# A change to a kernel

A Trainium2 kernel in raw Bass. Each change is traced through the code before it is run; then its result is given, and at the end why.

## The inputs

From the reference program:

~~~python
kernel_name = 'mk_xattn_ffn_d1_seqx_r4_ae64a7'
~~~

The reference program's inputs, by name, type and shape:

~~~text
x: float32 [4, 512, 512]
ctx_1024: float32 [4, 512, 256]
L0_xattn_in_proj_w: float32 [512, 256]
L0_xattn_conv_w: float32 [512, 1, 4]
L0_xattn_conv_b: float32 [512]
L0_xattn_x_proj_w: float32 [48, 512]
L0_xattn_dt_proj_w: float32 [512, 16]
L0_xattn_dt_proj_b: float32 [512]
L0_xattn_A_log: float32 [512, 16]
L0_xattn_D: float32 [512]
L0_ffn_factors: float32 [8, 512, 512]
L0_ffn_bias: float32 [512]
~~~

## The kernel

This version passes the check below. Parts that the changes do not touch are left out, as marked.

~~~python
from contextlib import ExitStack
import concourse.bass as bass
from concourse import mybir
ALU = mybir.AluOpType
ACT = mybir.ActivationFunctionType
F32 = mybir.dt.float32
U32 = mybir.dt.uint32
P = 128
BATCH, L, DM = 4, 512, 256
DI, N, TAPS, RANK = 512, 16, 4, 16
KB = DI // P
CB = DM // P
FR = 8
PAIRS = N // 2
STEPS = BATCH * KB
EPS = 1e-5
H_RING = 4
BC_ROW = 32
POLY_BELOW = 2.0 ** -7
SQ_SCALE = 3.0 ** -0.5
def build(nc, x, ctxT, w_inT, channel, x_projT, dt_wT, factors, bias, out):
    bc_dram = nc.dram_tensor("bc_scratch", (BATCH, 2 * N, L), F32, kind="Internal").ap()
    with ExitStack() as ctx:
        def sb(name, shape, dt=F32):
            return ctx.enter_context(nc.sbuf_tensor(name, shape, dt))
        def ps(name, shape):
            return ctx.enter_context(nc.psum_tensor(name, shape, F32))
        def sem(name):
            return ctx.enter_context(nc.semaphore(name))
        ident = sb("ident", [P, P])
        diag_d = sb("diag_d", [P, KB, P])
        ones_row = sb("ones_row", [P, P])
        bias_row = sb("bias_row", [P, DI])
        w_in = sb("w_in", [P, CB, DI])
        chan = sb("chan", [P, KB, TAPS + 2 + N])
        cw = chan[:, :, 0:TAPS]
# ... lines 37 to 43 stand in the diff
        ctx_sb = sb("ctx_sb", [P, CB, L])
        x1 = sb("x1", [P, BATCH * KB * DI])
        b_rep = sb("b_rep", [P, PAIRS, 2, L])
# ... lines 47 to 53 stand in the diff
        gt = sb("gt", [P, 2, L])
        g_stat = sb("g_stat", [P, 6])
        g_mv = sb("g_mv", [P, 2])
        g_r = sb("g_r", [P, 6])
# ... lines 58 to 64 stand in the diff
        h = sb("h", [P, H_RING, 2, L])
        yg = sb("yg", [P, L])
        xn = sb("xn", [P, DI])
        xnT = sb("xnT", [P, KB, P])
        t_stat = sb("t_stat", [P, 6])
        t_mv = sb("t_mv", [P, 2])
        t_r = sb("t_r", [P, 6])
# ... lines 72 to 80 stand in the diff
        x_landed = sem("x_landed")
        ident_zero = sem("ident_zero")
# ... lines 83 to 89 left out
        f_scaled = sem("f_scaled")
        in_mm = sem("in_mm")
        tap = sem("tap")
        conv = sem("conv")
        u_abs, u_exp, u_ln, u_arg, u_sig, u_done = (sem(f"u_{n}") for n in ("abs", "exp", "ln", "arg", "sig", "done"))
# ... lines 95 to 98 left out
        bc_evac = sem("bc_evac")
        dtl_evac = sem("dtl_evac")
        bc_stored = sem("bc_stored")
        b_landed = [sem(f"b_landed{j}") for j in range(PAIRS)]
        c_landed = [sem(f"c_landed{j}") for j in range(PAIRS)]
        d_mm, d_abs, d_exp, d_ln, d_sq, d_poly, d_mask, d_sel, d_dt, d_dtu = (
            sem(f"d_{n}") for n in ("mm", "abs", "exp", "ln", "sq", "poly", "mask", "sel", "dt", "dtu"))
        y_init = sem("y_init")
# ... lines 107 to 111 left out
        gated = sem("gated")
        y_turned = sem("y_turned")
        x1_added = sem("x1_added")
# ... lines 115 to 117 left out
        def x1_block(b, k):
            return x1[:, bass.ds(b * (KB * DI) + k * DI, DI)]
        def x1_columns(b, k):
            return x1[:, bass.ds(b * (KB * DI), KB * DI)].rearrange("p (t d) -> p t d", t=KB)[:, :, k * P:(k + 1) * P]
        block = ctx.enter_context(nc.Block())
        @block.sync
        def _(sp):
# ... lines 125 to 131 stand in the diff
            sp.dma_start(x1[:, 0:KB * DI].rearrange("p (t d) -> p t d", t=KB),
                         x[0].rearrange("(t p) d -> p t d", p=P)).then_inc(x_landed, 16)
            sp.wait_ge(in_mm, KB)
            sp.wait_ge(ctx_landed, 16)
            sp.dma_start(ctx_sb[:], ctxT[:, 1, :].rearrange("(c p) l -> p c l", p=P)).then_inc(ctx_landed, 16)
            def spread_bc(b):
                sp.wait_ge(bc_evac, b + 1)
                sp.dma_start(bc_dram[bass.ds(b, 1)].rearrange("b n l -> (b n) l"),
                             bc[BC_ROW:BC_ROW + 2 * N, :]).then_inc(bc_stored, 16)
# ... lines 141 to 151 stand in the diff
                                 ).then_inc(c_landed[j], 16)
            def store(b, k):
# ... lines 154 to 199 stand in the diff
                    tr = pe.transpose(work1[:, t * P:(t + 1) * P], yg[:, t * P:(t + 1) * P], ident[:])
                tr.then_inc(y_turned, 1)
            def turn_xn(t):
                pe.wait_ge(t_xn, t + 1)
                for k in range(KB):
                    tr = pe.transpose(work1[:, k * P:(k + 1) * P], xn[:, k * P:(k + 1) * P], ident[:])
                tr.then_inc(t_turned, 1)
            def last_layer(t):
                pe.wait_ge(t_xnT, t + 1)
# ... lines 209 to 275 stand in the diff
            dt_proj(0)
# ... lines 277 to 289 stand in the diff
                if t == STEPS - KB:
                    pe.wait_ge(x1_added, STEPS)
                else:
                    pe.wait_ge(t_final, t)
                turn_xn(t)
                last_layer(t)
        @block.scalar
# ... lines 297 to 303 stand in the diff
            def u_abs_(n, k):
                act.wait_ge(conv, n * 3 + 3)
                act.activation(ut[:, k % 2, :], acc[:, k % 2, :], ACT.Abs).then_inc(u_abs, 1)
            def u_exp_(n, k):
                act.wait_ge(u_abs, n + 1)
                act.activation(ut[:, k % 2, :], ut[:, k % 2, :], ACT.Exp, scale=-1.0).then_inc(u_exp, 1)
            def u_ln_(n, k):
                act.wait_ge(u_exp, n + 1)
                act.activation(ut[:, k % 2, :], ut[:, k % 2, :], ACT.Ln, bias=1.0).then_inc(u_ln, 1)
            def u_sig_(n, k):
                act.wait_ge(u_arg, n + 1)
                act.activation(ut[:, k % 2, :], ut[:, k % 2, :], ACT.Exp).then_inc(u_sig, 1)
            def g_lnv_(n):
                act.wait_ge(g_aggr, n + 1)
                act.activation(g_r[:, 0:1], g_mv[:, 1:2], ACT.Ln, bias=eps_col).then_inc(g_lnv, 1)
            def g_expv_(n):
                act.wait_ge(g_lnv, n + 1)
                act.activation(g_r[:, 1:2], g_r[:, 0:1], ACT.Exp, scale=-0.5).then_inc(g_expv, 1)
            def g_zn_(b, k, n):
                act.wait_ge(g_newton, n * 4 + 4)
                act.activation(gate[:, k, :], x1_block(b, k), ACT.Identity, bias=g_r[:, 5:6],
# ... lines 325 to 331 stand in the diff
                act.wait_ge(g_abs, n + 1)
                act.activation(gt[:, k % 2, :], gt[:, k % 2, :], ACT.Exp, scale=-1.0).then_inc(g_exp, 1)
            def g_ln_(n, k):
                act.wait_ge(g_exp, n + 1)
                act.activation(gt[:, k % 2, :], gt[:, k % 2, :], ACT.Ln, bias=1.0).then_inc(g_ln, 1)
            def g_sig_(n, k):
                act.wait_ge(g_arg, n + 1)
# ... lines 339 to 355 stand in the diff
            def d_ln_(n):
                act.wait_ge(d_exp, n + 1)
                act.activation(l_dt[:], e_dt[:], ACT.Ln, bias=1.0).then_inc(d_ln, 1)
            def d_sq_(n):
                act.activation(q_dt[:], e_dt[:], ACT.Square, scale=SQ_SCALE, bias=sq_col).then_inc(d_sq, 1)
            def t_lnv_(t):
                act.wait_ge(t_aggr, t + 1)
                act.activation(t_r[:, 0:1], t_mv[:, 1:2], ACT.Ln, bias=eps_col).then_inc(t_lnv, 1)
            def t_expv_(t):
                act.wait_ge(t_lnv, t + 1)
# ... lines 366 to 457 stand in the diff
                conv_tap(banks[k], k, k)
                u_abs_(k, k)
                u_exp_(k, k)
                u_ln_(k, k)
                u_sig_(k, k)
            x_evac(0)
            d_abs_(0)
            d_exp_(0)
            d_ln_(0)
            d_sq_(0)
            act.activation(a_neg[:], a_log, ACT.Exp).then_inc(a_exp, 1)
            act.wait_ge(a_exp, 1)
            act.activation(a_neg[:], a_neg[:], ACT.Copy, scale=-1.0).then_inc(a_ready, 1)
            act.wait_ge(x_landed, 16)
            for k in range(KB - 1):
                g_lnv_(k)
                g_expv_(k)
                g_zn_(0, k, k)
                g_abs_(k, k)
# ... lines 477 to 487 stand in the diff
                t_expv_(t)
                t_xn_(BATCH - 1, k, t)
                t_xnT_(t)
        @block.vector
        def _(dve):
            def conv_rest(bank, n, k):
                for i in range(1, TAPS):
                    if i == 1:
                        dve.wait_ge(tap, n + 1)
                    else:
                        dve.wait_ge(conv, n * 3 + i - 1)
                    dve.scalar_tensor_tensor(out=acc[:, k % 2, i:L], in0=bank[:, 0:L - i],
                                             scalar=cw[:, k, TAPS - 1 - i:TAPS - i], in1=acc[:, k % 2, i:L],
                                             op0=ALU.mult, op1=ALU.add).then_inc(conv, 1)
            def u_arg_(n, k):
                dve.wait_ge(u_ln, n + 1)
# ... lines 504 to 510 stand in the diff
                dve.bn_aggr(g_mv[:], g_stat[:]).then_inc(g_aggr, 1)
            def refine(r, mv, done, n):
                dve.scalar_tensor_tensor(out=r[:, 2:3], in0=mv[:, 1:2], scalar=EPS, in1=r[:, 1:2],
                                         op0=ALU.add, op1=ALU.mult).then_inc(done, 1)
                dve.wait_ge(done, n * 4 + 1)
                dve.scalar_tensor_tensor(out=r[:, 3:4], in0=r[:, 2:3], scalar=-0.5, in1=r[:, 1:2],
                                         op0=ALU.mult, op1=ALU.mult).then_inc(done, 1)
                dve.wait_ge(done, n * 4 + 2)
                dve.scalar_tensor_tensor(out=r[:, 4:5], in0=r[:, 3:4], scalar=1.5, in1=r[:, 1:2],
                                         op0=ALU.add, op1=ALU.mult).then_inc(done, 1)
                dve.wait_ge(done, n * 4 + 3)
                dve.scalar_tensor_tensor(out=r[:, 5:6], in0=mv[:, 0:1], scalar=-1.0, in1=r[:, 4:5],
                                         op0=ALU.mult, op1=ALU.mult).then_inc(done, 1)
# ... lines 524 to 526 left out
            def g_arg_(n, k):
                dve.wait_ge(g_ln, n + 1)
                dve.scalar_tensor_tensor(out=gt[:, k % 2, :], in0=gate[:, k, :], scalar=0.0, in1=gt[:, k % 2, :],
                                         op0=ALU.min, op1=ALU.subtract).then_inc(g_arg, 1)
            def softplus(n, k):
                dve.wait_ge(d_exp, n + 1)
                dve.tensor_scalar(m_dt[:], e_dt[:], POLY_BELOW, None, ALU.is_ge).then_inc(d_mask, 1)
                dve.wait_ge(d_sq, n + 1)
                dve.scalar_tensor_tensor(out=q_dt[:], in0=q_dt[:], scalar=13.0 / 16.0, in1=e_dt[:],
                                         op0=ALU.add, op1=ALU.mult).then_inc(d_poly, 1)
                dve.wait_ge(d_ln, n + 1)
                dve.wait_ge(d_mask, n + 1)
# ... lines 539 to 553 stand in the diff
                                       dbu[:, j % 2].rearrange("p i l -> p (i l)"), 0.0, ALU.mult, ALU.add
                                       ).then_inc(scanned, 1)
            def times_c(b, s, j):
# ... lines 557 to 576 stand in the diff
                dve.bn_aggr(t_mv[:], t_stat[:]).then_inc(t_aggr, 1)
            def t_refine(t):
                dve.wait_ge(t_expv, t + 1)
                refine(t_r, t_mv, t_newton, t)
# ... lines 581 to 637 stand in the diff
            dve.wait_ge(ident_ready, 1)
            dve.wait_ge(ch_landed, 16)
            for k in range(KB):
                dve.tensor_scalar(diag_d[:, k, :], ident[:], dsk[:, k:k + 1], None, ALU.mult).then_inc(diag_ready, 1)
            softplus(0, 0)
            dve.wait_ge(x_landed, 16)
            for k in range(KB - 1):
# ... lines 645 to 655 stand in the diff
                t_refine(t)
                t_final_(BATCH - 1, k, t)
        @block.gpsimd
# ... lines 659 to 675 stand in the diff
            def load_factor(r):
                src = factors[r].rearrange("(k p) e -> p k e", p=P)
                if r == 0:
                    pool.dma_start(fsum[:], src).then_inc(f_landed, 16)
# ... lines 680 to 699 stand in the diff
                               pattern=[[-1, P]], channel_multiplier=1).then_inc(ident_ready, 1)
            for k in range(KB):
                u_times(k, k)
# ... lines 703 to 711 stand in the diff
    from concourse.bass_utils import run_bass_kernel_spmd
    a = {n: np.asarray(v) for n, v in inputs.items()}
    f32 = np.float32
    xp = np.zeros((DI, BC_ROW + 2 * N), f32)
    xp[:, 0:RANK] = a["L0_xattn_x_proj_w"].T[:, 0:RANK]
    xp[:, BC_ROW:] = a["L0_xattn_x_proj_w"].T[:, RANK:]
    arrays = {
        "x": a["x"],
        "ctxT": a["ctx_1024"].transpose(2, 0, 1),
        "w_inT": a["L0_xattn_in_proj_w"].T,
        "channel": np.concatenate([a["L0_xattn_conv_w"].reshape(DI, TAPS), a["L0_xattn_conv_b"][:, None],
                                   a["L0_xattn_D"][:, None], a["L0_xattn_A_log"]], axis=1),
        "x_projT": xp,
        "dt_wT": np.concatenate([a["L0_xattn_dt_proj_w"].T, a["L0_xattn_dt_proj_b"][None]]),
        "factors": a["L0_ffn_factors"],
        "bias": a["L0_ffn_bias"].reshape(1, DI),
# ... lines 728 to 732 left out
    out = nc.dram_tensor("out", (BATCH, L, DI), F32, kind="ExternalOutput").ap()
# ... lines 734 to 736 left out
~~~

## The check

Each version is built for the chip and then run in the instruction-level simulator with its race detector on. The run must end, and the outputs must be finite and agree with the reference within bounds. A version can fail by a data race, a semaphore race, a deadlock, NaN or inf, wrong values, a read of memory that it has not written, or a refusal by the build. The simulator fills memory that was never written with NaN and refuses most reads of bytes that still belong to an earlier tile.

## Change 1, to the kernel above

~~~diff
--- before.py
+++ after.py
@@ -37,7 +37,7 @@
         cb = chan[:, :, TAPS]
         dsk = chan[:, :, TAPS + 1]
         a_log = chan[:, :, TAPS + 2:]
-        w_x = sb("w_x", [P, KB, P])
+        w_x = sb("w_x", [P, KB, 2 * N + BC_ROW])
         w_dt = sb("w_dt", [P, DI])
         a_neg = sb("a_neg", [P, KB, N])
         fsum = sb("fsum", [P, KB, DI])
@@ -47,7 +47,7 @@
         c_rep = sb("c_rep", [P, PAIRS, 2, L])
         bc = sb("bc", [2 * N + BC_ROW, L])
         dt_low = sb("dt_low", [P, L])
-        u = sb("u", [P, KB, L])
+        u = sb("u", [P, 2, KB, L])
         acc = sb("acc", [P, 2, L])
         ut = sb("ut", [P, 2, L])
         gate = sb("gate", [P, KB, L])
@@ -58,7 +58,7 @@
         e_dt = sb("e_dt", [P, L])
         l_dt = sb("l_dt", [P, L])
         q_dt = sb("q_dt", [P, L])
-        m_dt = sb("m_dt", [P, L], U32)
+        m_dt = sb("m_dt", [P, L], mybir.dt.uint8)
         dt = sb("dt", [P, 2, L])
         dtu = sb("dtu", [P, 2, L])
         dbu = sb("dbu", [P, 2, 2, L])
@@ -72,9 +72,10 @@
         cols = sb("cols", [P, 2])
         eps_col, sq_col = cols[:, 0:1], cols[:, 1:2]
         dA = ps("dA", [P, 2, 2, L])
-        y = [ps(f"y{i}", [P, L]) for i in range(2)]
+        y = ps("y", [P, L])
         work0 = ps("work0", [P, L])
         work1 = ps("work1", [P, L])
+        work2 = ps("work2", [P, L])
         w_in_landed, w_x_landed, w_dt_landed, bias_landed, ch_landed = (
             sem(f"{n}_landed") for n in ("w_in", "w_x", "w_dt", "bias", "ch"))
         ctx_landed = sem("ctx_landed")
@@ -125,7 +126,7 @@
             sp.dma_start(ctx_sb[:], ctxT[:, 0, :].rearrange("(c p) l -> p c l", p=P)).then_inc(ctx_landed, 16)
             sp.dma_start(w_in[:], w_inT.rearrange("(c p) e -> p c e", p=P)).then_inc(w_in_landed, 16)
             sp.dma_start(chan[:], channel.rearrange("(k p) t -> p k t", p=P)).then_inc(ch_landed, 16)
-            sp.dma_start(w_x[:, :, 0:2 * N + BC_ROW], x_projT.rearrange("(k p) e -> p k e", p=P)).then_inc(w_x_landed, 16)
+            sp.dma_start(w_x[:], x_projT.rearrange("(k p) e -> p k e", p=P)).then_inc(w_x_landed, 16)
             sp.wait_ge(pads_ready, 1)
             sp.dma_start(w_dt[0:RANK + 1, :], dt_wT).then_inc(w_dt_landed, 16)
             sp.dma_start(bias_row[0:1, :], bias).then_inc(bias_landed, 16)
@@ -141,11 +142,11 @@
                 sp.wait_ge(bc_stored, (b + 1) * 16)
                 rows = bc_dram[bass.ds(b, 1)].rearrange("b n l -> b (n l)")
                 for j in range(PAIRS):
-                    if not (isinstance(b, int) and b == 0):
+                    if b > 0:
                         sp.wait_ge(mulb, b * (KB * PAIRS) - PAIRS + j + 1)
                     sp.dma_start(b_rep[:, j].rearrange("p i l -> p (i l)"),
                                  rows[:, 2 * j * L:(2 * j + 2) * L].to_broadcast([P, 2 * L])).then_inc(b_landed[j], 16)
-                    if not (isinstance(b, int) and b == 0):
+                    if b > 0:
                         sp.wait_ge(mulc, b * (KB * PAIRS) - PAIRS + j + 1)
                     sp.dma_start(c_rep[:, j].rearrange("p i l -> p (i l)"),
                                  rows[:, (N + 2 * j) * L:(N + 2 * j + 2) * L].to_broadcast([P, 2 * L])
@@ -154,46 +155,46 @@
                 sp.wait_ge(t_final, b * KB + k + 1)
                 sp.dma_start(out[bass.ds(b, 1), k * P:(k + 1) * P, :].rearrange("b p d -> (b p) d"),
                              x1_block(b, k)).then_inc(out_stored, 16)
-            def batch(b, first, last, more_ctx):
-                if not last:
+            spread_bc(0)
+            for b in range(BATCH):
+                if b + 1 < BATCH:
                     sp.wait_ge(x_landed, (b + 1) * 16)
-                    sp.dma_start(x1[:, bass.ds((b + 1) * (KB * DI), KB * DI)].rearrange("p (t d) -> p t d", t=KB),
-                                 x[bass.ds(b + 1, 1)].rearrange("b (t p) d -> p (b t) d", p=P)).then_inc(x_landed, 16)
-                if not first:
-                    for k in range(KB - 1):
-                        store(b - 1, k)
-                if not last:
-                    if more_ctx:
-                        sp.wait_ge(in_mm, (b + 2) * KB)
-                        sp.wait_ge(ctx_landed, (b + 2) * 16)
-                        sp.dma_start(ctx_sb[:], ctxT[:, bass.ds(b + 2, 1), :].rearrange("(c p) b l -> p c (b l)", p=P)
-                                     ).then_inc(ctx_landed, 16)
+                    sp.dma_start(x1[:, (b + 1) * KB * DI:(b + 2) * KB * DI].rearrange("p (t d) -> p t d", t=KB),
+                                 x[b + 1].rearrange("(t p) d -> p t d", p=P)).then_inc(x_landed, 16)
+                if b >= 2:
+                    store(b - 2, KB - 1)
+                if b >= 1:
+                    store(b - 1, 0)
+                if b + 2 < BATCH:
+                    sp.wait_ge(in_mm, (b + 2) * KB)
+                    sp.wait_ge(ctx_landed, (b + 2) * 16)
+                    sp.dma_start(ctx_sb[:], ctxT[:, b + 2, :].rearrange("(c p) l -> p c l", p=P)
+                                 ).then_inc(ctx_landed, 16)
+                if b >= 1:
+                    store(b - 1, 1)
+                if b + 1 < BATCH:
                     spread_bc(b + 1)
-                if not first:
-                    store(b - 1, KB - 1)
-            spread_bc(0)
-            batch(0, True, False, True)
-            batch(1, False, False, True)
-            batch(2, False, False, False)
-            batch(3, False, True, False)
+                if b >= 1:
+                    store(b - 1, 2)
+            store(BATCH - 2, KB - 1)
             for k in range(KB):
                 store(BATCH - 1, k)
             sp.wait_ge(out_stored, STEPS * 16)
         @block.tensor
         def _(pe):
-            def in_proj(bank, s, k):
+            def in_proj(bank, k):
                 for c in range(CB):
                     mm = pe.matmul(bank[:], w_in[:, c, k * P:(k + 1) * P], ctx_sb[:, c, :],
                                    start=(c == 0), stop=(c == CB - 1))
                 mm.then_inc(in_mm, 1)
-            def x_proj(ks):
+            def x_proj(ub, ks):
                 for k in ks:
-                    mm = pe.matmul(work0[:], w_x[:, k, :], u[:, k, :], start=(k == 0), stop=(k == KB - 1),
-                                   skip_group_check=True)
+                    mm = pe.matmul(work2[0:2 * N + BC_ROW, :], w_x[:, k, :], u[:, ub % 2, k, :], start=(k == 0),
+                                   stop=(k == KB - 1))
                 if KB - 1 in ks:
                     mm.then_inc(x_mm, 1)
             def dt_proj(k):
-                pe.matmul(work0[:], w_dt[:, k * P:(k + 1) * P], dt_low[:], start=True, stop=True).then_inc(d_mm, 1)
+                pe.matmul(work2[:], w_dt[:, k * P:(k + 1) * P], dt_low[:], start=True, stop=True).then_inc(d_mm, 1)
             def turn_y(s):
                 pe.wait_ge(gated, s + 1)
                 for t in range(KB):
@@ -209,67 +210,65 @@
                 for k in range(KB):
                     pe.matmul(work1[:], xnT[:, k, :], fsum[:, k, :], start=(k == 0), stop=False)
                 pe.matmul(work1[:], ones_row[:], bias_row[:], start=False, stop=True).then_inc(t_ffn, 1)
-            def state_sum(s, k, j):
+            def state_sum(s, j):
                 pe.wait_ge(mulc, s * PAIRS + j + 1)
                 for i in range(2):
-                    mm = pe.matmul(y[k % 2][:], ident[:], h[:, j % H_RING, i, :], start=False,
+                    mm = pe.matmul(y[:], ident[:], h[:, j % H_RING, i, :], start=False,
                                    stop=(j == PAIRS - 1 and i == 1))
                 mm.then_inc(summed, 1)
-            def step(b, k, first, last):
-                s = b * KB + k
+            def step(s):
+                b, k = divmod(s, KB)
                 for j in range(PAIRS):
                     if j == 0:
+                        if k == KB - 1 and b < BATCH - 1:
+                            pe.wait_ge(u_done, s + KB - 2)
+                            pe.wait_ge(d_dt, s + 1)
+                            x_proj(b + 1, range(KB - 1))
+                            pe.wait_ge(u_done, s + KB + 1)
+                            x_proj(b + 1, [KB - 1])
+                        if s + 5 < STEPS:
+                            pe.wait_ge(ctx_landed, ((s + 5) // KB + 1) * 16)
+                            pe.wait_ge(conv, (s + 5) * 3)
+                            in_proj(work0, (s + 5) % KB)
+                    if j == 1:
                         pe.wait_ge(u_done, s + 1)
-                        if not (first and k < 2):
-                            pe.wait_ge(gated, s - 1)
-                        pe.matmul(y[k % 2][:], diag_d[:, k, :], u[:, k, :], start=True, stop=False).then_inc(y_init, 1)
-                        if not last:
+                        if s > 0:
+                            pe.wait_ge(gated, s)
+                        pe.matmul(y[:], diag_d[:, k, :], u[:, b % 2, k, :], start=True, stop=False
+                                  ).then_inc(y_init, 1)
+                    if j == 2 and s >= KB + 1:
+                        last_layer(s - KB - 1)
+                    if j == 3 and s + 1 < STEPS:
+                        if k == KB - 1:
+                            pe.wait_ge(bc_evac, b + 2)
+                            pe.wait_ge(dtl_evac, b + 2)
+                        else:
                             pe.wait_ge(d_dt, s + 1)
-                            pe.wait_ge(ctx_landed, (b + 2) * 16)
-                            in_proj(work0, s + KB, k)
-                    if j == 1 and not (first and k == 0):
-                        if not first and not (isinstance(b, int) and b == 1 and k == 0):
+                        dt_proj((k + 1) % KB)
+                    if j == 4 and s > 0:
+                        if s >= KB + 1:
                             pe.wait_ge(t_final, s - KB)
                         turn_y(s - 1)
-                    if j == 3 and k == KB - 1 and not last:
-                        pe.wait_ge(tap, s + KB + 1)
-                        pe.wait_ge(conv, (s + KB + 1) * 3)
-                        x_proj(range(KB - 1))
-                    if j == 4 and k < KB - 1:
-                        if not last:
-                            pe.wait_ge(tap, s + KB + 1)
-                            pe.wait_ge(conv, (s + KB + 1) * 3)
-                        else:
-                            pe.wait_ge(d_dt, s + 1)
-                        dt_proj(k + 1)
-                    if j == 5:
-                        if not first:
-                            pe.wait_ge(x1_added, s)
-                            turn_xn(s - KB)
-                        if k == KB - 1 and not last:
-                            pe.wait_ge(u_done, s + KB + 1)
-                            x_proj([KB - 1])
-                    if j == 6:
-                        if k == KB - 1 and not last:
-                            pe.wait_ge(bc_evac, b + 2)
-                            pe.wait_ge(dtl_evac, b + 2)
-                            dt_proj(0)
-                        if not first:
-                            last_layer(s - KB)
                     if j > 0:
-                        state_sum(s, k, j - 1)
-                state_sum(s, k, PAIRS - 1)
-            banks = [work0, work1, y[0], y[1]]
+                        state_sum(s, j - 1)
+                if s >= KB:
+                    pe.wait_ge(x1_added, s)
+                    turn_xn(s - KB)
+                state_sum(s, PAIRS - 1)
+            banks = [work0, work1, work2, y]
             pe.wait_ge(ctx_landed, 16)
             pe.wait_ge(w_in_landed, 16)
             for k in range(KB):
-                in_proj(banks[k], k, k)
+                in_proj(banks[k], k)
+            pe.wait_ge(ctx_landed, 32)
+            pe.wait_ge(conv, 3)
+            in_proj(work0, 0)
             pe.wait_ge(w_x_landed, 16)
             pe.wait_ge(pads_ready, 1)
-            pe.wait_ge(conv, 3)
+            pe.wait_ge(conv, 9)
             for k in range(KB):
                 pe.wait_ge(u_done, k + 1)
-                x_proj([k])
+                x_proj(0, [k])
             pe.wait_ge(w_dt_landed, 16)
             pe.wait_ge(bc_evac, 1)
             pe.wait_ge(dtl_evac, 1)
@@ -277,13 +276,12 @@
             pe.wait_ge(ident_ready, 1)
             pe.wait_ge(diag_ready, KB)
             pe.wait_ge(conv, 3 * KB)
-            for k in range(KB):
-                step(0, k, True, False)
-            pe.wait_ge(f_scaled, 1)
-            pe.wait_ge(bias_landed, 16)
-            for b in range(1, BATCH):
-                for k in range(KB):
-                    step(b, k, False, b == BATCH - 1)
+            for s in range(STEPS):
+                if s == KB + 1:
+                    pe.wait_ge(f_scaled, 1)
+                    pe.wait_ge(bias_landed, 16)
+                step(s)
+            last_layer(STEPS - KB - 1)
             pe.wait_ge(t_final, STEPS - KB)
             turn_y(STEPS - 1)
             for t in range(STEPS - KB, STEPS):
@@ -297,7 +295,7 @@
         def _(act):
             def conv_tap(bank, n, k):
                 act.wait_ge(in_mm, n + 1)
-                if not (isinstance(n, int) and n < 2):
+                if n >= 2:
                     act.wait_ge(u_done, n - 1)
                 act.activation(acc[:, k % 2, :], bank[:], ACT.Identity, bias=cb[:, k:k + 1],
                                scale=cw[:, k, TAPS - 1:TAPS]).then_inc(tap, 1)
@@ -325,7 +323,7 @@
                                scale=g_r[:, 4:5]).then_inc(g_zn, 1)
             def g_abs_(n, k):
                 act.wait_ge(g_zn, n + 1)
-                if not (isinstance(n, int) and n < 2):
+                if n >= 2:
                     act.wait_ge(g_done, n - 1)
                 act.activation(gt[:, k % 2, :], gate[:, k, :], ACT.Abs).then_inc(g_abs, 1)
             def g_exp_(n, k):
@@ -339,17 +337,17 @@
                 act.activation(gt[:, k % 2, :], gt[:, k % 2, :], ACT.Exp).then_inc(g_sig, 1)
             def x_evac(b):
                 act.wait_ge(x_mm, b + 1)
-                if not (isinstance(b, int) and b == 0):
+                if b > 0:
                     act.wait_ge(bc_stored, b * 16)
                     act.wait_ge(d_mm, b * KB)
-                act.activation(bc[BC_ROW:BC_ROW + 2 * N, :], work0[BC_ROW:BC_ROW + 2 * N, :], ACT.Copy
+                act.activation(bc[BC_ROW:BC_ROW + 2 * N, :], work2[BC_ROW:BC_ROW + 2 * N, :], ACT.Copy
                                ).then_inc(bc_evac, 1)
-                act.activation(dt_low[0:RANK, :], work0[0:RANK, :], ACT.Copy).then_inc(dtl_evac, 1)
+                act.activation(dt_low[0:RANK, :], work2[0:RANK, :], ACT.Copy).then_inc(dtl_evac, 1)
             def d_abs_(n):
                 act.wait_ge(d_mm, n + 1)
-                if not (isinstance(n, int) and n == 0):
+                if n > 0:
                     act.wait_ge(d_dt, n)
-                act.activation(e_dt[:], work0[:], ACT.Abs).then_inc(d_abs, 1)
+                act.activation(e_dt[:], work2[:], ACT.Abs).then_inc(d_abs, 1)
             def d_exp_(n):
                 act.wait_ge(d_abs, n + 1)
                 act.activation(e_dt[:], e_dt[:], ACT.Exp, scale=-1.0).then_inc(d_exp, 1)
@@ -366,92 +364,78 @@
                 act.activation(t_r[:, 1:2], t_r[:, 0:1], ACT.Exp, scale=-0.5).then_inc(t_expv, 1)
             def t_xn_(b, k, t):
                 act.wait_ge(t_newton, t * 4 + 4)
-                if not (isinstance(t, int) and t == 0):
+                if t > 0:
                     act.wait_ge(t_turned, t)
                 act.activation(xn[:], x1_block(b, k), ACT.Identity, bias=t_r[:, 5:6], scale=t_r[:, 4:5]
                                ).then_inc(t_xn, 1)
             def t_xnT_(t):
                 act.wait_ge(t_turned, t + 1)
-                if not (isinstance(t, int) and t == 0):
+                if t > 0:
                     act.wait_ge(t_ffn, t)
                 act.activation(xnT[:].rearrange("p k l -> p (k l)"), work1[:], ACT.Copy).then_inc(t_xnT, 1)
             def decay(s, k, j, i):
                 act.activation(dA[:, j % 2, i, 1:L], dt[:, k % 2, 1:L], ACT.Exp,
                                scale=a_neg[:, k, 2 * j + i:2 * j + i + 1]).then_inc(exp_done, 1)
-            def step(b, k, first, last):
-                s = b * KB + k
-                kg = (k + KB - 1) % KB
-                ng = s + KB - 1
-                bg = b if k == 0 else b + 1
-                gates = not last or k == 0
-                tail = not first
-                act.wait_ge(d_dt, s + 1)
+            def step(s):
+                b, k = divmod(s, KB)
+                nu, ng, nt = s + KB + 1, s + KB - 1, s - KB
+                is_u, is_g, is_t, is_d = nu < STEPS, ng < STEPS, nt >= 0, s + 1 < STEPS
+                g_ends = 1 <= s and ng - 1 < STEPS
                 for j in range(PAIRS):
-                    if j == 1 and gates:
-                        g_lnv_(ng)
-                    if j == 2 and not last:
-                        u_abs_(s + KB, k)
-                    if j == 3 and not last:
-                        u_ln_(s + KB, k)
-                    if j == 4:
-                        if tail:
-                            t_expv_(s - KB)
-                        if not last:
-                            u_sig_(s + KB, k)
+                    if j == 2:
+                        if nt >= 1:
+                            t_xnT_(nt - 1)
+                        if is_g:
+                            g_lnv_(ng)
+                        if g_ends:
+                            g_sig_(ng - 1, (ng - 1) % KB)
+                    if j == 3 and k == KB - 1 and is_d:
+                        x_evac(b + 1)
+                    if j == 4 and is_u:
+                        u_abs_(nu, nu % KB)
                     if j == 5:
-                        if gates:
-                            g_abs_(ng, kg)
-                        if k < KB - 1:
+                        if is_u:
+                            u_ln_(nu, nu % KB)
+                        if is_d:
                             d_abs_(s + 1)
-                    if j == 6:
-                        if k < KB - 1:
-                            d_exp_(s + 1)
-                        if gates:
-                            g_exp_(ng, kg)
-                    if j == 7 and gates:
-                        g_sig_(ng, kg)
-                    if not (first and k == 0 and j < 2):
+                    if j == 6 and is_d:
+                        d_ln_(s + 1)
+                        d_sq_(s + 1)
+                    if j == 7:
+                        if is_u:
+                            u_sig_(nu, nu % KB)
+                        if is_g:
+                            g_abs_(ng, ng % KB)
+                    if s * PAIRS + j >= 2:
                         act.wait_ge(scanned, s * PAIRS + j - 1)
                     decay(s, k, j, 0)
-                    if j == 0 and not last:
-                        conv_tap(work0, s + KB, k)
-                    if j == 1 and gates:
-                        g_expv_(ng)
-                    if j == 2 and not last:
-                        u_exp_(s + KB, k)
-                    if j == 3:
-                        if gates:
-                            if not (first and k == 0):
-                                act.wait_ge(gated, s)
-                            g_zn_(bg, kg, ng)
-                        if tail:
-                            t_lnv_(s - KB)
-                    if j == 4 and tail:
-                        t_xn_(b - 1, k, s - KB)
-                    if j == 5:
-                        if tail:
-                            t_xnT_(s - KB)
-                        if k == KB - 1 and not last:
-                            x_evac(b + 1)
-                    if j == 6:
-                        if k < KB - 1:
-                            d_ln_(s + 1)
-                            d_sq_(s + 1)
-                        elif not last:
-                            d_abs_(s + 1)
-                        if gates:
-                            g_ln_(ng, kg)
-                    if j == 7 and k == KB - 1 and not last:
+                    if j == 2:
+                        if is_g:
+                            g_expv_(ng)
+                        if is_u:
+                            conv_tap(work0, nu, nu % KB)
+                    if j == 4 and is_u:
+                        u_exp_(nu, nu % KB)
+                    if j == 5 and is_d:
                         d_exp_(s + 1)
+                    if j == 6 and is_g:
+                        if s > 0:
+                            act.wait_ge(gated, s)
+                        g_zn_(ng // KB, ng % KB, ng)
+                    if j == 7 and is_t:
+                        t_lnv_(nt)
+                        t_expv_(nt)
                     decay(s, k, j, 1)
-                    if j == 4 and first and k == 2:
+                    if j == 4 and s == 2:
                         act.wait_ge(f_landed, FR * 16)
                         act.activation(fsum[:], fsum[:], ACT.Copy, scale=FR ** -0.5).then_inc(f_scaled, 1)
-                if k == KB - 1 and not last:
-                    d_ln_(s + 1)
-                    d_sq_(s + 1)
+                if is_g:
+                    g_exp_(ng, ng % KB)
+                    g_ln_(ng, ng % KB)
+                if is_t:
+                    t_xn_(nt // KB, nt % KB, nt)
             act.preload_act_table_set("natural_log_exp_and_others")
-            banks = [work0, work1, y[0], y[1]]
+            banks = [work0, work1, work2, y]
             act.wait_ge(ch_landed, 16)
             act.wait_ge(pads_ready, 1)
             for k in range(KB):
@@ -477,11 +461,17 @@
                 g_exp_(k, k)
                 g_ln_(k, k)
                 g_sig_(k, k)
+            conv_tap(work0, KB, 0)
+            u_abs_(KB, 0)
+            u_exp_(KB, 0)
+            u_ln_(KB, 0)
+            u_sig_(KB, 0)
             act.wait_ge(a_ready, 1)
             act.wait_ge(da_zero, 1)
-            for b in range(BATCH):
-                for k in range(KB):
-                    step(b, k, b == 0, b == BATCH - 1)
+            for s in range(STEPS):
+                act.wait_ge(d_dt, s + 1)
+                step(s)
+            t_xnT_(STEPS - KB - 1)
             for k in range(KB):
                 t = STEPS - KB + k
                 t_lnv_(t)
@@ -504,7 +494,7 @@
                 dve.scalar_tensor_tensor(out=ut[:, k % 2, :], in0=acc[:, k % 2, :], scalar=0.0, in1=ut[:, k % 2, :],
                                          op0=ALU.min, op1=ALU.subtract).then_inc(u_arg, 1)
             def g_stats(b, k, n):
-                if not (isinstance(n, int) and n == 0):
+                if n > 0:
                     dve.wait_ge(g_zn, n)
                 dve.bn_stats(g_stat[:], x1_block(b, k)).then_inc(g_bn, 1)
                 dve.wait_ge(g_bn, n + 1)
@@ -539,15 +529,15 @@
                 dve.wait_ge(d_poly, n + 1)
                 dve.copy_predicated(q_dt[:], m_dt[:], l_dt[:]).then_inc(d_sel, 1)
                 dve.wait_ge(d_sel, n + 1)
-                if not (isinstance(n, int) and n < 2):
+                if n >= 2:
                     dve.wait_ge(exp_done, (n - 1) * (2 * PAIRS))
                     dve.wait_ge(d_dtu, n - 1)
-                dve.scalar_tensor_tensor(out=dt[:, k % 2, :], in0=work0[:], scalar=0.0, in1=q_dt[:],
+                dve.scalar_tensor_tensor(out=dt[:, k % 2, :], in0=work2[:], scalar=0.0, in1=q_dt[:],
                                          op0=ALU.max, op1=ALU.add).then_inc(d_dt, 1)
             def scan(s, j):
                 dve.wait_ge(exp_done, (s * PAIRS + j) * 2 + 2)
                 dve.wait_ge(mulb, s * PAIRS + j + 1)
-                if not (isinstance(s, int) and s * PAIRS + j < H_RING):
+                if s * PAIRS + j >= H_RING:
                     dve.wait_ge(summed, s * PAIRS + j + 1 - H_RING)
                 dve.tensor_tensor_scan(h[:, j % H_RING].rearrange("p i l -> p (i l)"),
                                        dA[:, j % 2].rearrange("p i l -> p (i l)"),
@@ -557,20 +547,21 @@
                 dve.wait_ge(scanned, s * PAIRS + j + 1)
                 dve.wait_ge(c_landed[j], (b + 1) * 16)
                 dve.tensor_tensor(h[:, j % H_RING], h[:, j % H_RING], c_rep[:, j], ALU.mult).then_inc(mulc, 1)
-            def gate_y(s, k):
+            def gate_y(s):
                 dve.wait_ge(summed, (s + 1) * PAIRS)
                 dve.wait_ge(g_done, s + 1)
-                if not (isinstance(s, int) and s == 0):
+                if s > 0:
                     dve.wait_ge(y_turned, s)
-                dve.tensor_tensor(yg[:], y[k % 2][:], gate[:, k, :], ALU.mult).then_inc(gated, 1)
-            def add_x1(b, k, s):
+                dve.tensor_tensor(yg[:], y[:], gate[:, s % KB, :], ALU.mult).then_inc(gated, 1)
+            def add_x1(s):
+                b, k = divmod(s, KB)
                 dve.wait_ge(y_turned, s + 1)
                 dve.wait_ge(g_zn, (b + 1) * KB)
                 dve.tensor_tensor(x1_columns(b, k), work1[:].rearrange("p (t d) -> p t d", t=KB),
                                   x1_columns(b, k), ALU.add).then_inc(x1_added, 1)
             def t_stats(b, k, t):
                 dve.wait_ge(x1_added, (b + 1) * KB)
-                if not (isinstance(t, int) and t == 0):
+                if t > 0:
                     dve.wait_ge(t_xn, t)
                 dve.bn_stats(t_stat[:], x1_block(b, k)).then_inc(t_bn, 1)
                 dve.wait_ge(t_bn, t + 1)
@@ -581,57 +572,50 @@
             def t_final_(b, k, t):
                 dve.wait_ge(t_ffn, t + 1)
                 dve.tensor_tensor(x1_block(b, k), work1[:], x1_block(b, k), ALU.add).then_inc(t_final, 1)
-            def step(b, k, first, last):
-                s = b * KB + k
-                ng = s + KB - 1
-                kg = (k + KB - 1) % KB
-                bg = b if k == 0 else b + 1
-                gates = not last or k == 0
-                kp, bp = (k - 1) % KB, (b if k else b - 1)
+            def step(s):
+                b, k = divmod(s, KB)
+                nu, ng, nt = s + KB + 1, s + KB - 1, s - KB
+                is_u, is_g, is_t, is_d = nu < STEPS, ng < STEPS, nt >= 0, s + 1 < STEPS
+                g_ends = 1 <= s and ng - 1 < STEPS
                 for j in range(PAIRS):
-                    if j == 0 and gates:
-                        if k == 1:
-                            dve.wait_ge(x_landed, (b + 2) * 16)
-                        g_stats(bg, kg, ng)
-                    if j == 1:
-                        if not (first and k == 0):
-                            gate_y(s - 1, kp)
-                        if not last:
-                            conv_rest(work0, s + KB, k)
+                    if j == 0:
+                        if is_g:
+                            dve.wait_ge(x_landed, (ng // KB + 1) * 16)
+                            g_stats(ng // KB, ng % KB, ng)
+                        if g_ends:
+                            g_arg_(ng - 1, (ng - 1) % KB)
+                    if j == 1 and s > 0:
+                        gate_y(s - 1)
                     if j == 2:
-                        if not (first and k == 0):
-                            add_x1(bp, kp, s - 1)
-                        if gates:
+                        if is_u:
+                            conv_rest(work0, nu, nu % KB)
+                        if is_g:
                             g_refine(ng)
-                    if j == 3 and not first:
-                        t_stats(b - 1, k, s - KB)
-                    if j == 4:
-                        if not last:
-                            u_arg_(s + KB, k)
-                        if not first:
-                            t_refine(s - KB)
-                    if j == 7:
-                        if k < KB - 1:
-                            softplus(s + 1, k + 1)
-                        if gates:
-                            g_arg_(ng, kg)
+                    if j == 4 and nt >= 1:
+                        t_final_((nt - 1) // KB, (nt - 1) % KB, nt - 1)
+                    if j == 5:
+                        if s > 0:
+                            add_x1(s - 1)
+                        if is_u:
+                            u_arg_(nu, nu % KB)
+                        if is_t:
+                            t_stats(nt // KB, nt % KB, nt)
+                    if j == 6 and is_d:
+                        softplus(s + 1, (k + 1) % KB)
+                    if j == 7 and is_t:
+                        t_refine(nt)
                     scan(s, j)
                     if j > 0:
                         times_c(b, s, j - 1)
                 times_c(b, s, PAIRS - 1)
-                if k == KB - 1 and not last:
-                    softplus(s + 1, 0)
-                if not first:
-                    t_final_(b - 1, k, s - KB)
             dve.memset(eps_col, EPS)
             dve.memset(sq_col, -0.75 * SQ_SCALE)
             dve.memset(w_dt[:], 0.0)
-            dve.memset(w_x[:, :, 2 * N + BC_ROW:P], 0.0)
             dve.memset(bias_row[:], 0.0)
             dve.memset(ones_row[:], 1.0)
             dve.memset(dt_low[:], 1.0).then_inc(pads_ready, 1)
             dve.memset(dA[:, :, :, 0:1], 0.0).then_inc(da_zero, 1)
-            banks = [work0, work1, y[0], y[1]]
+            banks = [work0, work1, work2, y]
             for k in range(KB):
                 conv_rest(banks[k], k, k)
                 u_arg_(k, k)
@@ -645,11 +629,13 @@
                 g_stats(0, k, k)
                 g_refine(k)
                 g_arg_(k, k)
-            for b in range(BATCH):
-                for k in range(KB):
-                    step(b, k, b == 0, b == BATCH - 1)
-            gate_y(STEPS - 1, KB - 1)
-            add_x1(BATCH - 1, KB - 1, STEPS - 1)
+            conv_rest(work0, KB, 0)
+            u_arg_(KB, 0)
+            for s in range(STEPS):
+                step(s)
+            t_final_(BATCH - 2, KB - 1, STEPS - KB - 1)
+            gate_y(STEPS - 1)
+            add_x1(STEPS - 1)
             for k in range(KB):
                 t = STEPS - KB + k
                 t_stats(BATCH - 1, k, t)
@@ -659,17 +645,19 @@
         def _(pool):
             def u_times(n, k):
                 pool.wait_ge(u_sig, n + 1)
-                pool.tensor_tensor(u[:, k, :], acc[:, k % 2, :], ut[:, k % 2, :], ALU.mult).then_inc(u_done, 1)
+                if n >= 2 * KB:
+                    pool.wait_ge(y_init, n - 2 * KB + 1)
+                pool.tensor_tensor(u[:, n // KB % 2, k, :], acc[:, k % 2, :], ut[:, k % 2, :], ALU.mult).then_inc(u_done, 1)
             def g_times(n, k):
                 pool.wait_ge(g_sig, n + 1)
                 pool.tensor_tensor(gate[:, k, :], gate[:, k, :], gt[:, k % 2, :], ALU.mult).then_inc(g_done, 1)
             def dt_times_u(n, k):
                 pool.wait_ge(d_dt, n + 1)
                 pool.wait_ge(u_done, n + 1)
-                pool.tensor_tensor(dtu[:, k % 2, :], dt[:, k % 2, :], u[:, k, :], ALU.mult).then_inc(d_dtu, 1)
+                pool.tensor_tensor(dtu[:, k % 2, :], dt[:, k % 2, :], u[:, n // KB % 2, k, :], ALU.mult).then_inc(d_dtu, 1)
             def times_b(b, s, k, j):
                 pool.wait_ge(b_landed[j], (b + 1) * 16)
-                if not (isinstance(s, int) and s * PAIRS + j < 2):
+                if s * PAIRS + j >= 2:
                     pool.wait_ge(scanned, s * PAIRS + j - 1)
                 pool.tensor_tensor(dbu[:, j % 2], b_rep[:, j],
                                    dtu[:, k % 2, :].unsqueeze(1).to_broadcast([P, 2, L]), ALU.mult).then_inc(mulb, 1)
@@ -680,20 +668,19 @@
                 else:
                     pool.wait_ge(f_landed, r * 16)
                     pool.dma_start(fsum[:], src, accum_op=ALU.add).then_inc(f_landed, 16)
-            def step(b, k, first, last):
-                s = b * KB + k
-                pool.wait_ge(d_dtu, s + 1)
+            def step(s):
+                b, k = divmod(s, KB)
+                nu, ng = s + KB + 1, s + KB - 1
                 for j in range(PAIRS):
-                    if j == 5 and not last:
-                        pool.wait_ge(y_init, s + 1)
-                        u_times(s + KB, k)
-                    if first and k == 0:
+                    if j == 3 and 1 <= s and ng - 1 < STEPS:
+                        g_times(ng - 1, (ng - 1) % KB)
+                    if s == 0:
                         load_factor(j)
                     times_b(b, s, k, j)
-                if not (last and k == KB - 1):
+                if s + 1 < STEPS:
                     dt_times_u(s + 1, (k + 1) % KB)
-                if not last or k == 0:
-                    g_times(s + KB - 1, (k + KB - 1) % KB)
+                if nu < STEPS:
+                    u_times(nu, nu % KB)
             pool.memset(ident[:], 0.0).then_inc(ident_zero, 1)
             pool.wait_ge(ident_zero, 1)
             pool.affine_select(out=ident[:], in_=ident[:], compare_op=ALU.not_equal, fill=1.0, base=0,
@@ -703,9 +690,10 @@
             dt_times_u(0, 0)
             for k in range(KB - 1):
                 g_times(k, k)
-            for b in range(BATCH):
-                for k in range(KB):
-                    step(b, k, b == 0, b == BATCH - 1)
+            u_times(KB, 0)
+            for s in range(STEPS):
+                pool.wait_ge(d_dtu, s + 1)
+                step(s)
 def kernel(**inputs):
     import numpy as np
     import concourse.bacc as bacc
~~~

### Trace

1. Hunks in order.
 - SBUF: `w_x` is 64 columns, `u` gets a batch slot, `m_dt` becomes uint8. PSUM: one `y`, new `work2`.
 - SP: whole `w_x` load; x, ctx and store order rewritten.
 - PE: `x_proj`/`dt_proj` write `work2`, `in_proj` runs 5 steps ahead, `last_layer` moves one step later, `turn_y` moves to j=4.
 - ACT, DVE, Pool: `step(s)` with nu=s+5, ng=s+3, nt=s-4. The `w_x` pad memset is removed. `u_times` gains a `y_init` wait. Prologues and epilogues are extended.

2. Space.
 - PSUM: `dA` takes 8 KiB (4 banks); `y`, `work0`, `work1`, `work2` take one each, 8 in all.
 - SBUF bytes per partition: ident 512, diag_d 2048, ones_row 512, bias_row 2048, w_in 4096, chan 352, w_x 1024, w_dt 2048, a_neg 256, fsum 8192, ctx_sb 4096 make 25184.
 - x1, b_rep and c_rep add 98304: 123488. bc and dt_low 4096, u 16384, acc and ut 8192, gate 8192, gt 4096 give 164448.
 - Small statistics 56, e/l/q_dt 6144, m_dt 512, dt and dtu 8192, dbu 8192, h 16384, yg, xn and xnT 6144, the rest 64: 210136.
 - The Trainium skill's SBUF page gives about 208 KiB usable. It fits by about 2,600 bytes.

3. Operands. `w_x[:, k, :]` is 64 wide, output `work2[0:64]`, and the DMA fills all 64 columns, so the removed memset leaves no gap. `x_evac` reads rows 32:64 and 0:16, both written. `dt_low` rows above 16 are 1.0 against zero `w_dt` rows. `m_dt` as uint8 receives `is_ge` results 0 or 1 and is read by `copy_predicated` under the same type. The Trainium skill does not say which mask widths that instruction takes; a small risk stays.

4. `x_proj(b + 1, range(KB - 1))` at s=3 reads u of n=4,5,6, which needs u_done 7, yet `pe.wait_ge(u_done, s + KB - 2)` asks only 5. Is n=6 unordered? The next wait is d_dt≥4. `softplus(3)` sits on DVE at step 2 j=6, after `scan(2, 5)`, which waits mulb≥22. Pool issues `times_b(2, 5)` after `u_times(6)`, the last instruction of its step 1. Each Q7 core works its own partitions in order, and completion needs all eight, so mulb 22 implies u_done 7. For s=7 the chain gives n=10, for s=11 n=14. k=3 has its own wait s+5=8, exact for n=7. The suspicion closes on `pe.wait_ge(d_dt, s + 1)`.

5. `work2`. In the prologue it holds in_proj 2; conv≥9 means `conv_rest(2)` and, through tap, `conv_tap(2)` are done before x_proj. `dt_proj(s+1)` at j=3 waits d_dt≥s+1, or both evacuations when k=3. x_proj at j=0 also waits d_dt≥s+1, so abs(s) and softplus(s) have read. The two x_proj calls have no other matmul between them, so one accumulation group is open in the bank.

6. `work0` and `acc`. in_proj(s+5) waits conv≥(s+5)*3, so n=s+4 is finished; at s=0 that is 15, met by the added DVE `conv_rest(work0, KB, 0)`. conv_tap(nu) waits u_done≥nu-1, freeing the slot of nu-2. The prologue's n=4 waits in_mm 5, u_done 3 and, on PE, ctx_landed 32.

7. u_times(8) overwrites u[0,0] after y_init≥1; x_proj(0) precedes that matmul on PE, and `dt_times_u(0)` is covered by Pool's own `pool.wait_ge(d_dtu, s + 1)`. The last, n=15, waits y_init≥8. This closes.

8. Single `y`. `y_init` at j=1 waits gated≥s, so gate_y(s-1) has read. gate_y waits summed≥(s+1)*8. Could DVE block first? gate_y(s-1) precedes scan(s,1) and of PE needs only step s-1; y_turned≥s-1 comes from PE step s-1 j=4. No cycle.

9. `work1` over step s: last_layer(s-5) at j=2 waits t_xnT≥s-4; t_final(s-5) on DVE j=4; turn_y(s-1) waits t_final≥s-4; add_x1(s-1) at DVE j=5; turn_xn(s-4) waits x1_added≥s; ACT copies xnT at the next j=2. At s=1 to 4 there is no t_final wait, but gated≥s follows add_x1(s-2) on DVE. Each transition has a wait.

10. Tail cycle check at s=4: PE's turn_xn(0), before `state_sum(4, 7)`, needs ACT's t_xn at its step end. That needs t_refine at DVE j=7, which needs t_expv, after ACT's decay(4,7,0), needing scanned 38, scan(4,5). None needs state_sum(4,7); scan(4,7) needs summed 36, already past. The last tail: t_xnT(11), last_layer(11), t_final(11), then turn_y(15); t_final≥12 matches.

11. Gates. At s=0, g_stats(3) at j=0, lnv and expv on ACT j=2, refine DVE j=2, g_zn ACT j=6, abs j=7, exp and ln at the end. At s=1, g_arg(3) at DVE j=0, g_sig(3) ACT j=2, g_times(3) Pool j=3. g_zn(s+3) overwrites the slot of gate s-1 after gated≥s. g_abs needs g_done≥ng-1, given at Pool step s-1. s=13 finishes n=15. add_x1(4b) needs g_zn≥4b+4, issued at step 4b.

12. dt chain: d_abs(s+1) ACT j=5, d_exp mid j=5, d_ln and d_sq j=6, softplus DVE j=6; the dt slot waits exp_done≥s*16 and d_dtu≥s. Order is sound, and exp work stays ahead of the scan that needs it.

13. SP. ctx 2 goes after in_mm 8 (step 2), used at step 3 under ctx_landed 48. ctx 3 goes after store(0,0) (t_final 1, step 5) and in_mm 12 (step 6), used at step 7. x for batch 2 is issued after spread_bc(1), about step 3, and needed at step 5. spread_bc(2) follows t_final 2 (step 6). Batch 3's spread follows t_final 6 (step 10) and bc_evac 4 (step 11). Stores number 3+4+4+1+4=16. No wait points forward.

14. Weighing: the riskiest new access is x_proj's read of u n=s+3 under a low u_done threshold; `pe.wait_ge(d_dt, s + 1)` closes it through mulb. The uint8 mask and the roughly 2,600 spare bytes are the residual risks. The forecast is that the version passes.

Verdict before the run: it passes the check (chance of passing: 85 in 100).

### Result

The version passed the check.

## Why change 1 passed

A near version deadlocked:

~~~text
DeadlockException: Deadlock detected!
simulate(): machine quiescent with 13 timeline(s) still parked — deadlock:
  Core 0: PE waits for SP, SP waits for DVE, DVE waits for ACT, ACT waits for PE.
  Core 0: PE is stuck at I-576 (EventSemaphore, just before kernel.py:187): ctx_landed (Sem105) is 48 and must be >= 64. SP I-132 (DMACopy, kernel.py:170) would add 16, but comes 2 instructions after I-129, where SP is stuck.
  Core 0: SP is stuck at I-129 (DMACopy, kernel.py:156): t_final (Sem185) is 2 and must be >= 3. DVE I-3089 (TensorTensor, kernel.py:574) would add 1, but comes 15 instructions after I-3061, where DVE is stuck; 13 more instructions would add to it.
[cut]
~~~

From that version to this one:

~~~diff
--- before.py
+++ after.py
@@ -156,26 +156,26 @@
                 sp.dma_start(out[bass.ds(b, 1), k * P:(k + 1) * P, :].rearrange("b p d -> (b p) d"),
                              x1_block(b, k)).then_inc(out_stored, 16)
-            def batch(b, first, last, more_ctx):
-                if not last:
+            spread_bc(0)
+            for b in range(BATCH):
+                if b + 1 < BATCH:
                     sp.wait_ge(x_landed, (b + 1) * 16)
-                    sp.dma_start(x1[:, bass.ds((b + 1) * (KB * DI), KB * DI)].rearrange("p (t d) -> p t d", t=KB),
-                                 x[bass.ds(b + 1, 1)].rearrange("b (t p) d -> p (b t) d", p=P)).then_inc(x_landed, 16)
-                if not first:
-                    for k in range(KB - 1):
-                        store(b - 1, k)
-                if not last:
-                    if more_ctx:
-                        sp.wait_ge(in_mm, (b + 2) * KB)
-                        sp.wait_ge(ctx_landed, (b + 2) * 16)
-                        sp.dma_start(ctx_sb[:], ctxT[:, bass.ds(b + 2, 1), :].rearrange("(c p) b l -> p c (b l)", p=P)
-                                     ).then_inc(ctx_landed, 16)
+                    sp.dma_start(x1[:, (b + 1) * KB * DI:(b + 2) * KB * DI].rearrange("p (t d) -> p t d", t=KB),
+                                 x[b + 1].rearrange("(t p) d -> p t d", p=P)).then_inc(x_landed, 16)
+                if b >= 2:
+                    store(b - 2, KB - 1)
+                if b >= 1:
+                    store(b - 1, 0)
+                if b + 2 < BATCH:
+                    sp.wait_ge(in_mm, (b + 2) * KB)
+                    sp.wait_ge(ctx_landed, (b + 2) * 16)
+                    sp.dma_start(ctx_sb[:], ctxT[:, b + 2, :].rearrange("(c p) l -> p c l", p=P)
+                                 ).then_inc(ctx_landed, 16)
+                if b >= 1:
+                    store(b - 1, 1)
+                if b + 1 < BATCH:
                     spread_bc(b + 1)
-                if not first:
-                    store(b - 1, KB - 1)
-            spread_bc(0)
-            batch(0, True, False, True)
-            batch(1, False, False, True)
-            batch(2, False, False, False)
-            batch(3, False, True, False)
+                if b >= 1:
+                    store(b - 1, 2)
+            store(BATCH - 2, KB - 1)
             for k in range(KB):
                 store(BATCH - 1, k)
~~~

The easiest place to break is the SP queue, which blocks in order. PE now projects five steps ahead: step 7 runs `pe.wait_ge(ctx_landed, ((s + 5) // KB + 1) * 16)` with the value 64 at j=0, after only the `x_proj` calls for batch 2 and their waits. That needs the load of context 3.

In the near version `batch(1, ...)` put `store(0, 0)`, `store(0, 1)` and `store(0, 2)` before that load. The third waits for `t_final` 3, which is `t_final_` for t=2. DVE issues that at step 7, j=4, behind work that depends on step 7's projection. The message shows this: PE has `ctx_landed` at 48 of 64, SP I-132 would raise it, and SP sits at I-129 with `t_final` at 2 of 3. The DVE and ACT links are likely `conv_rest(work0, 12, 0)` waiting on `tap`, and `conv_tap(work0, 12, 0)` waiting on `in_mm` 13.

In this version only `store(b - 1, 0)` stands before the load at b=1. It needs `t_final` 1, reached at step 5, and `in_mm` 12 is reached at step 6. Both precede step 7, so the load can be issued. The rule comes from the code: a queue's earlier waits must be met by work that does not itself depend on its later load; here, by steps before the one that needs it. The old order was safe in the passing kernel because context 3 was first needed at step 8, by `in_proj(work0, s + KB, k)`, and t=2 was finished at the end of step 6.

The trace in hindsight. The forecast was right. Step 13 decided it: context 3 follows `t_final` 1 at step 5 and `in_mm` 12 at step 6, and is used at step 7. Its count of 16 stores is also right. Step 14 ranked the `x_proj` read of `u` as riskiest; step 4 closes that soundly (`mulb` 22 follows `u_times(6)`), but the deadlock risk nearest to hand was the SP order. The pass settles the uint8 mask and the spare bytes, about 2,600 (sum recounted as 210136), for the build and simulator; a chip was not run.

To carry over. When a producer is moved further ahead, list every wait that stands before its input load on the in-order issuing queue, and check that each is met by work that does not depend on the load, such as a step before the one that first needs it.
